# A change to a kernel

A Trainium2 kernel in raw Bass. Each change is traced through the code before it is run; then its result is given, and at the end why.

## The inputs

From the reference program:

~~~python
kernel_name = 'mk_sandwich_d1_jaxref_r4_da72ca'
_drawn_inputs = setup_inputs
def setup_inputs(seed: int=0):
    np.random.seed(seed)
    _w = jnp.asarray
    def _L0_attn_setup():
        import jax, jax.numpy as jnp
        import numpy as np
        DIM = 256
        DIM_HEAD = 64
        HEADS = DIM // DIM_HEAD
        B, N = (2, 512)
        LN_EPS = 1e-05
        RMS_EPS = 1e-08
        def _rmsnorm(x, gamma):
            d = x.shape[-1]
            norm = jnp.linalg.norm(x, axis=-1, keepdims=True) * d ** (-0.5)
            return x / jnp.maximum(norm, RMS_EPS) * gamma
        def _layernorm(x, gamma, beta):
            mu = jnp.mean(x, axis=-1, keepdims=True)
            var = jnp.var(x, axis=-1, keepdims=True)
            return (x - mu) * jax.lax.rsqrt(var + LN_EPS) * gamma + beta
        key = jax.random.key(seed)
        ks = jax.random.split(key, 8)
        s = DIM ** (-0.5)
        return {'x': jax.random.normal(ks[0], (B, N, DIM), dtype=jnp.float32), 'ln_gamma': jnp.ones((DIM,), jnp.float32), 'ln_beta': jnp.zeros((DIM,), jnp.float32), 'q_gamma': jnp.ones((DIM_HEAD,), jnp.float32), 'k_gamma': jnp.ones((DIM_HEAD,), jnp.float32), 'w_q': jax.random.normal(ks[1], (DIM, DIM), jnp.float32) * s, 'w_k': jax.random.normal(ks[2], (DIM, DIM), jnp.float32) * s, 'w_v': jax.random.normal(ks[3], (DIM, DIM), jnp.float32) * s, 'w_o': jax.random.normal(ks[4], (DIM, DIM), jnp.float32) * s, 'b_o': jnp.zeros((DIM,), jnp.float32)}
    _L0_attn_in = _L0_attn_setup()
    def _L0_ffn_setup():
        import jax, jax.numpy as jnp
        import numpy as np
        B, S, H, E = (2, 2048, 256, 8)
        SCALE = 0.5
        key = jax.random.key(seed)
        k1, k2 = jax.random.split(key)
        x = jax.random.normal(k1, (B, S, H), dtype=jnp.float32)
        gate_w = jax.random.normal(k2, (E, H), dtype=jnp.float32) * 0.02
        coeff = SCALE * (1.0 + 0.05 * jnp.arange(E, dtype=jnp.float32))
        expert_w = coeff[:, None, None] * jnp.eye(H, dtype=jnp.float32)
        return {'x': x, 'gate_w': gate_w, 'expert_w': expert_w}
    _L0_ffn_in = _L0_ffn_setup()
    _d = {'L0_attn_x': _L0_attn_in['x'], 'L0_attn_ln_gamma': _L0_attn_in['ln_gamma'], 'L0_attn_ln_beta': _L0_attn_in['ln_beta'], 'L0_attn_q_gamma': _L0_attn_in['q_gamma'], 'L0_attn_k_gamma': _L0_attn_in['k_gamma'], 'L0_attn_w_q': _L0_attn_in['w_q'], 'L0_attn_w_k': _L0_attn_in['w_k'], 'L0_attn_w_v': _L0_attn_in['w_v'], 'L0_attn_w_o': _L0_attn_in['w_o'], 'L0_attn_b_o': _L0_attn_in['b_o'], 'L0_ffn_gate_w': _L0_ffn_in['gate_w'], 'L0_ffn_expert_w': _L0_ffn_in['expert_w']}
    _x0 = _d['L0_attn_x']
    _d['L0_attn_x'] = jax.random.normal(jax.random.fold_in(jax.random.key(seed), 1), (2, 2048, 256), dtype=_x0.dtype)
    del _x0
    return _d
def setup_inputs(seed=0):
    import zlib
    import numpy as np
    out = dict(_drawn_inputs(seed))
    spreads = {'L0_attn_ln_gamma': (1.0, 0.2),
     'L0_attn_ln_beta': (0.0, 0.1),
     'L0_attn_q_gamma': (1.0, 0.2),
     'L0_attn_k_gamma': (1.0, 0.2),
     'L0_attn_b_o': (0.0, 0.1)}
    factors = {}
    for name, (base, spread) in spreads.items():
        noise = np.random.default_rng([zlib.crc32(name.encode()), seed]).standard_normal(out[name].shape)
        drawn = base * np.exp(spread * noise) if base else spread * noise
        out[name] = jnp.asarray(drawn.astype(out[name].dtype))
    for name, factor in factors.items():
        out[name] = (out[name] * factor).astype(out[name].dtype)
    return out
~~~

## The kernel

This version passes the check below. Parts that the changes do not touch are left out, as marked.

~~~python
import math
from contextlib import ExitStack
import concourse.bass as bass
from concourse import mybir
def build(nc, x, wqkvT, woT, weT, wgT, ln_gamma, ln_beta, q_gamma, k_gamma, b_o, out):
    f32, f32r, f16, u32 = mybir.dt.float32, mybir.dt.float32r, mybir.dt.float16, mybir.dt.uint32
    ALU, ACT, AX = mybir.AluOpType, mybir.ActivationFunctionType, mybir.AxisListType
    P = 128
    NB, N, D = x.shape
    DH = q_gamma.shape[0]
    H = D // DH
    KH = D // P
    NE = wgT.shape[1]
    NT = N // P
    TG = 4
    NG = NT // TG
    QB = 1024
    NQB = N // QB
    QT = QB // P
    BANK = 512
    STEPS = NQB * NT
    LAG = 3
    NEF, NEP = 2, 4
    VW = DH + 1 + DH
    VS = VW + 1
    XR = 4
    LN_EPS, RMS_EPS = 1e-5, 1e-8
# ... lines 28 to 31 left out
    with ExitStack() as ctx:
        def sb(name, shape, dt):
            return ctx.enter_context(nc.sbuf_tensor(name, shape, dt))
        def sem(name):
            return ctx.enter_context(nc.semaphore(name))
        x_all = sb("x_all", [P, NB * NT, D], f32)
        wqkv_h, wqkv_l = (sb(n, [P, KH, 3 * D], f32r) for n in ("wqkv_h", "wqkv_l"))
        wo_h, wo_l = (sb(n, [P, KH, D], f32r) for n in ("wo_h", "wo_l"))
        we_h, we_l = (sb(n, [P, KH, NE * D], f32r) for n in ("we_h", "we_l"))
        wg_h, wg_l = (sb(n, [P, KH, NE], f32r) for n in ("wg_h", "wg_l"))
        q_T = sb("q_T", [P, H * N], f16)
        k_T = sb("k_T", [P, 2, H * N], f16)
        v_mm = sb("v_mm", [P, NT * H, VS], f16)
        attn = sb("attn", [P, H * NQB * QT, DH], f32)
        lsum = sb("lsum", [P, H * NQB * QT], f32)
        e_f = sb("e_f", [P, NEF, QB], f32)
# ... lines 48 to 53 stand in the diff
        qk_n = e_f32[:, 1536:1536 + 2 * D]
        e_h32 = e_h[:, :, :].rearrange("p s n -> p (s n)")
# ... lines 56 to 66 stand in the diff
        part = sb("part", [P, 4], f32)
        st = sb("st", [P, TG, 6], f32)
        mv = sb("mv", [P, TG, 2], f32)
        var, sd, rs = (sb(n, [P, TG], f32) for n in ("var", "sd", "rs"))
        ss, nr, nm, rn = (sb(n, [P, 2 * H], f32) for n in ("ss", "nr", "nm", "rn"))
        rcol = sb("rcol", [P, 2 * H], f32)
        qn2 = sb("qn2", [P, NT, H], f32)
        qmx = sb("qmx", [P, H], f32)
# ... lines 75 to 89 stand in the diff
        ps_S = [bank(0, 2), bank(2, 2)]
        ps_O = bank(4, 4).rearrange("p (b c) -> p b c", c=BANK)[:, :, 0:2 * VW].rearrange(
            "p b (q c) -> p b q c", c=VW)
        ps_T = bank(0, 2).rearrange("p (k c) -> p k c", k=KH)
        ps_QK = [bank(2), bank(3)]
        ps_V = [bank(4)[:, 0:D], bank(5)[:, 0:D]]
        ps_TQ = bank(6).bitcast(f16)[:, 0:H * P]
# ... lines 97 to 103 stand in the diff
        raw_wqkv = raw_q[:, 0:KH * 3 * D].rearrange("p (k n) -> p k n", k=KH)
        raw_wo = raw_q[:, KH * 3 * D:KH * 4 * D].rearrange("p (k n) -> p k n", k=KH)
        raw_wg = sb("raw_wg", [P, KH, NE], f32)
# ... lines 107 to 129 stand in the diff
        s_S, s_PV, s_T3, s_Y, s_T4, s_G, s_X = sems("pe", "S PV T3 Y T4 G X")
        x_d = x.rearrange("b (t p) d -> p (b t) d", p=P)
        out_d = out.rearrange("b (t p) d -> p (b t) d", p=P)
        def spread(ap, axis, n):
            ap = ap.unsqueeze(axis)
            shape = list(ap.shape)
            shape[axis] = n
            return ap.to_broadcast(shape)
        ACT_H = set(range(0, STEPS, 2))
        block = ctx.enter_context(nc.Block())
        @block.sync
        def _(sp):
            sp.dma_start(x_all[:, 0:TG, :], x_d[:, 0:TG, :]).then_inc(s_x, 16)
            sp.dma_start(raw_wqkv, wqkvT.rearrange("(k p) n -> p k n", p=P)).then_inc(s_wq, 16)
            sp.dma_start(raw_wo, woT.rearrange("(k p) n -> p k n", p=P)).then_inc(s_wq, 16)
            with sp.Fori(1, NB * NG) as g:
                wait(sp, s_x, g * 16)
# ... lines 147 to 153 stand in the diff
        @block.gpsimd
        def _(pool):
            start_at_one(pool, "pool")
            for m in (ident, ident16):
                pool.memset(m[:, :], 0.0).then_inc(s_id, 1)
            pool.memset(ones[:, :], 1.0).then_inc(s_ones, 1)
            for e in range(NE):
                pool.memset(rank[:, e:e + 1], float(NE - e)).then_inc(s_rank, 1)
            for i in range(2 * H):
                pool.memset(rcol[:, i:i + 1], 1.0 if i < H else 1.0 / KSCALE).then_inc(s_rank, 1)
            pool.memset(v_mm[:, :, DH:DH + 1], 1.0).then_inc(s_ones, 1)
            wait(pool, s_id, 2)
            for m in (ident, ident16):
# ... lines 167 to 181 stand in the diff
            for col, src in ((gam, ln_gamma), (bet, ln_beta)):
                for k in range(KH):
                    act.dma_start(col[:, k:k + 1], src[k * P:(k + 1) * P].rearrange("(p o) -> p o", o=1)).then_inc(s_small, 16)
            for dst, src in ((gam_row, ln_gamma), (bet_row, ln_beta), (bo_row, b_o), (qg_row, q_gamma), (kg_row, k_gamma)):
                act.dma_start(dst[:, :], src.partition_broadcast(P)).then_inc(s_small, 16)
# ... lines 187 to 189 left out
            act.activation(wqkv_h[:, :, :], raw_wqkv, ACT.Copy).then_inc(s_wh, 1)
            act.activation(wo_h[:, :, :], raw_wo, ACT.Copy).then_inc(s_wh, 1)
            wait(act, s_small, 160)
            act.activation(wg_h[:, :, :], raw_wg[:, :, :], ACT.Copy).then_inc(s_wh, 1)
            act.activation(xhat[:, 0:KH, :], raw_wqkv[:, :, 2 * D:3 * D], ACT.Square, accum_out=part[:, 0:1]).then_inc(s_prepA, 1)
            act.activation(sq[:, 0:D], gam_row[:, :], ACT.Square, accum_out=part[:, 1:2]).then_inc(s_prepA, 1)
            act.activation(sq[:, D:2 * D], bet_row[:, :], ACT.Square, accum_out=part[:, 2:3]).then_inc(s_prepA, 1)
            wait(act, s_we, 16)
            act.activation(we_h[:, :, :], raw_we, ACT.Copy).then_inc(s_wh, 1)
            wait(act, s_prep, 6)
            act.activation(tmp[7], tmp[6], ACT.Sqrt).then_inc(s_prepA, 1)
            def ln_root(g):
                wait(act, s_var, g + 1)
                act.activation(sd[:, :], var[:, :], ACT.Sqrt).then_inc(s_sd, 1)
# ... lines 204 to 225 left out
            with act.Fori(0, NB) as b:
# ... lines 227 to 237 left out
                act.activation(nm[:, 0:H], bank(0)[:, 0:H], ACT.Sqrt).then_inc(s_mx, 1)
                wait(act, s_nb, 2 * b + 2)
                def exp_step(hh, h, k):
                    s = hh * STEPS + k
                    wait(act, s_S, s + 1)
                    if not (isinstance(h, int) and k < NEF):
                        wait(act, s_El, s - NEF + 1)
                    act.activation(e_f[:, k % NEF, :], ps_S[k % 2], ACT.Exp, bias=bias_of(h), scale=CESC).then_inc(s_E, 1)
                    if k in ACT_H:
                        if not (isinstance(h, int) and k < NEP):
                            wait(act, s_PV, s - NEP + 1)
                        act.activation(e_h[:, k % NEP, :], ps_S[k % 2], ACT.Exp, bias=bias_of(h), scale=CESC).then_inc(s_EhA, 1)
                def low_out(unit):
                    wait(act, s_PV, unit * NT + NT)
                    wait(act, s_Oev, 2 * unit)
                    act.activation(ov_l[:, :, :].rearrange("p (b q) d -> p b q d", q=2), ps_O[:, :, :, DH + 1:],
                                   ACT.Copy).then_inc(s_OL, 1)
                def bias_of(h):
                    return nbias[:, h:h + 1] if isinstance(h, int) else nbias[:, bass.ds(h, 1)]
                def head_act(b, h):
                    hh = b * H + h
                    for k in range(STEPS):
                        exp_step(hh, h, k)
                        if k % NT == LAG - 1 and not (isinstance(h, int) and k < NT):
                            low_out(hh * NQB + k // NT - 1)
                head_act(b, 0)
# ... lines 264 to 288 stand in the diff
            wait(dve, s_prepP, 1)
            wait(dve, s_prepA, 3)
            dve.tensor_scalar(tmp[4], part[:, 1:2], float(D), None, ALU.mult).then_inc(s_prep, 1)
            wait(dve, s_prep, 1)
            dve.tensor_tensor(tmp[5], tmp[4], part[:, 2:3], ALU.add).then_inc(s_prep, 1)
            wait(dve, s_prep, 2)
            dve.tensor_scalar(tmp[8], bank(0)[:, 0:1], 2.0, None, ALU.mult).then_inc(s_prep, 1)
            wait(dve, s_prep, 3)
            dve.tensor_tensor(tmp[9], tmp[5], tmp[8], ALU.mult).then_inc(s_prep, 1)
# ... lines 298 to 300 left out
            dve.tensor_scalar(tmp[6], tmp[10], 2.0 ** -28, None, ALU.mult).then_inc(s_prep, 1)
            wait(dve, s_small, 160)
            dve.tensor_tensor(gq[:, :], qg_row[:, :], kg_row[:, :], ALU.mult).then_inc(s_prep, 1)
            wait(dve, s_prep, 7)
            dve.tensor_reduce(tmp[0], gq[:, :], AX.X, ALU.max, apply_absolute_value=True).then_inc(s_prep, 1)
            wait(dve, s_prep, 8)
            dve.tensor_scalar(tmp[1], tmp[0], 1e-30, 1.0 / QMAX, ALU.max, ALU.mult).then_inc(s_prep, 1)
            wait(dve, s_prep, 9)
            dve.reciprocal(tmp[2], tmp[1]).then_inc(s_prep, 1)
            wait(dve, s_prepA, 4)
            dve.reciprocal(tmp[11], tmp[7]).then_inc(s_prep, 1)
# ... lines 312 to 315 left out
            dve.reciprocal(CIV, CV).then_inc(s_prep, 1)
            dve.reciprocal(tmp[3], CQ).then_inc(s_prep, 1)
            wait(dve, s_prep, 15)
            dve.tensor_scalar(CESC, tmp[3], 1.0 / (KSCALE * math.sqrt(DH)), None, ALU.mult).then_inc(s_prep, 1)
# ... lines 320 to 325 left out
            def link(ins):
                ins.then_inc(s_dve, 1)
                chain[0] += 1
            def follow():
                wait(dve, s_dve, chain[1] + chain[0])
# ... lines 331 to 386 left out
            with dve.Fori(0, NB) as b:
# ... lines 388 to 400 left out
                dve.tensor_scalar(qmD[:, :], ident[0:H, 0:H], qmT[:, 0:1], None, ALU.mult).then_inc(s_mxD, 1)
                wait(dve, s_mx, b + 1)
                dve.tensor_scalar(nbias[:, :], nm[:, 0:H], CESC, None, ALU.mult).then_inc(s_nb, 1)
                wait(dve, s_nb, 2 * b + 1)
                dve.tensor_scalar(nbias[:, :], nbias[:, :], -KSCALE * math.sqrt(DH), TOP, ALU.mult, ALU.add).then_inc(s_nb, 1)
                def parts(hh, h, k):
# ... lines 407 to 409 left out
                    if k in ACT_H:
                        wait(dve, s_EhA, hh * len(ACT_H) + k // 2 + 1)
                    else:
                        wait(dve, s_E, s + 1)
                        dve.tensor_copy(e_h[:, k % NEP, :], e_f[:, k % NEF, :]).then_inc(s_EhD, 1)
                        wait(dve, s_EhD, hh * (STEPS - len(ACT_H)) + k // 2 + 1)
                    dve.tensor_tensor(e_l[:, k % NEP, :], e_f[:, k % NEF, :], e_h[:, k % NEP, :], ALU.subtract).then_inc(s_El, 1)
                def sum_out(unit, local):
                    wait(dve, s_OL, unit + 1)
                    a = attn[:, bass.ds(local * QT, QT), :] if not isinstance(local, int) else attn[:, local * QT:local * QT + QT, :]
                    lv = lsum[:, bass.ds(local * QT, QT)] if not isinstance(local, int) else lsum[:, local * QT:local * QT + QT]
                    dve.tensor_tensor(a.rearrange("p (b q) d -> p b q d", q=2), ps_O[:, :, :, 0:DH],
                                      ov_l[:, :, :].rearrange("p (b q) d -> p b q d", q=2), ALU.add).then_inc(s_Oev, 1)
                    dve.tensor_copy(lv.rearrange("p (b q) -> p b q", q=2), ps_O[:, :, :, DH]).then_inc(s_Oev, 1)
                def head_dve(b, h):
                    hh = b * H + h
                    for k in range(STEPS):
                        if k % NT == LAG - 1 and not (isinstance(h, int) and k < NT):
                            u = k // NT - 1
                            sum_out(hh * NQB + u, h * NQB + u)
                        parts(hh, h, k)
                head_dve(b, 0)
# ... lines 432 to 537 stand in the diff
            def split_mm(dst, terms, start=True):
                n = len(terms)
                for i, (l, r) in enumerate(terms):
                    ins = pe.matmul(dst, l, r, start=(i == 0), stop=(i == n - 1))
                return ins
            wait(pe, s_ones, 1)
            wait(pe, s_prepA, 1)
            pe.matmul(bank(0)[:, 0:1], ones[:, :], part[:, 0:1], start=True, stop=True).then_inc(s_prepP, 1)
            wait(pe, s_id, 4)
            wait(pe, s_prep, 3)
            wait(pe, s_ws, 1)
            def transpose_group(g, done):
                for k in range(KH):
# ... lines 551 to 561 stand in the diff
                wait(pe, s_vl, n - 1 if t else n)
                split_mm(ps_QK[t % 2], three(t, wqkv_h, wqkv_l, 0, 2 * D))
                split_mm(ps_V[t % 2], three(t, wqkv_h, wqkv_l, 2 * D, 3 * D)).then_inc(s_P, 1)
            def transpose_qk(g, t):
# ... lines 566 to 571 left out
                for h in range(H):
                    for a in range(2):
                        ins = pe.transpose(ps_TK[:, (2 * h + a) * P:(2 * h + a + 1) * P],
                                           qk_s[:, H + h, a * DH:(a + 2) * DH], ident16[:, :])
                ins.then_inc(s_T2, 1)
            with pe.Fori(0, NB) as b:
                with pe.Fori(0, NG) as gi:
                    g = b * NG + gi
                    wait(pe, s_xh, g * TG + TG)
                    wait(pe, s_y, KH * g)
# ... lines 582 to 589 left out
                pe.transpose(bank(0)[0:H, 0:P], qmx[:, :], ident[:, :]).then_inc(s_mxT, 1)
# ... lines 591 to 595 left out
                def scores(hh, h, k):
                    s = hh * STEPS + k
                    qb, j = k // NT, k % NT
                    first = isinstance(h, int)
# ... lines 600 to 604 left out
                    for a in range(2):
# ... lines 606 to 609 left out
                        for c in range(QB // BANK):
                            at = qb * QB + c * BANK
                            qt = q_T[:, h * N + at:h * N + at + BANK] if first else q_T[:, bass.ds(h * N + at, BANK)]
                            ins = pe.matmul(ps_S[k % 2][:, c * BANK:(c + 1) * BANK], kt, qt, start=(a == 0), stop=(a == 1),
                                            skip_group_check=True)
                    nc.disable_value_cache = True
                    ins.then_inc(s_S, 1)
                def pv(hh, h, k, unit):
# ... lines 618 to 620 left out
                    if j == 0:
                        wait(pe, s_Oev, 2 * unit)
                    at = j * H + h
# ... lines 624 to 626 left out
                    for q in range(QT):
                        for e, w in ((e_h, VW), (e_l, DH + 1)):
                            ins = pe.matmul(ps_O[:, q // 2, q % 2, 0:w], e[:, k % NEP, q * P:(q + 1) * P], v(w),
# ... lines 630 to 632 left out
                    ins.then_inc(s_PV, 1)
                def head_pe(b, h):
                    hh = b * H + h
                    for k in range(STEPS):
                        scores(hh, h, k)
                        if k >= LAG:
                            pv(hh, h, k - LAG, hh * NQB + (k - LAG) // NT)
                        elif not isinstance(h, int):
                            pv(hh - 1, h - 1, STEPS + k - LAG, hh * NQB - 1)
                head_pe(b, 0)
                with pe.Fori(1, H) as h:
                    head_pe(b, h)
# ... lines 645 to 672 stand in the diff
    from concourse.bass_utils import run_bass_kernel_spmd
    def get(name):
        return np.asarray(inputs[name])
    we = get("L0_ffn_expert_w")
    arrays = {
        "x": get("L0_attn_x"),
        "wqkvT": np.concatenate([get("L0_attn_w_" + n).T for n in "qkv"], axis=1),
        "woT": get("L0_attn_w_o").T,
# ... lines 681 to 695 left out
~~~

## The check

Each version is built for the chip and then run in the instruction-level simulator with its race detector on. The run must end, and the outputs must be finite and agree with the reference within bounds. A version can fail by a data race, a semaphore race, a deadlock, NaN or inf, wrong values, a read of memory that it has not written, or a refusal by the build. The simulator fills memory that was never written with NaN and refuses most reads of bytes that still belong to an earlier tile.

## Change 1, to the kernel above

~~~diff
--- before.py
+++ after.py
@@ -48,6 +48,7 @@
         e_h, e_l = (sb(n, [P, NEP, QB], f16) for n in ("e_h", "e_l"))
         ov_l = sb("ov_l", [P, QT, DH], f32)
         y_h, y_l = (sb(n, [P, KH, TG * P], f32r) for n in ("y_h", "y_l"))
+        n_h, n_l = (sb(n, [P, KH, TG * P], f32r) for n in ("n_h", "n_l"))
         e_f32 = e_f[:, :, :].rearrange("p s n -> p (s n)")
         y_f = e_f32[:, 0:KH * TG * P].rearrange("p (k n) -> p k n", k=KH)
         sq = e_f32[:, 1024:1024 + 2 * D]
@@ -56,11 +57,18 @@
         xhat = e_h32[:, 0:2 * TG * D].bitcast(f32).rearrange("p (t d) -> p t d", d=D)
         qk_s = e_h32[:, 2048:2048 + 6 * H * DH].rearrange("p (h c) -> p h c", h=2 * H)
         q_sq = e_h32[:, 3584:3584 + 2 * D].bitcast(f32)
+        k32 = k_T[:, :, :].rearrange("p a n -> p (a n)").bitcast(f32)
+        q32 = q_T[:, :].bitcast(f32)
+        xa = q32[:, 0:TG * D].rearrange("p (t d) -> p t d", d=D)
+        xn = q32[:, TG * D:2 * TG * D].rearrange("p (t d) -> p t d", d=D)
+        xe = k32[:, 0:NT * D].rearrange("p (t d) -> p t d", d=D)
+        f_b = k32[:, NT * D:(NT + 2) * D].rearrange("p (i d) -> p i d", d=D)
         ident = sb("ident", [P, P], f32)
         ident16 = sb("ident16", [P, P], f16)
         ones = sb("ones", [P, P], f32)
         gam, bet = (sb(n, [P, KH], f32) for n in ("gam", "bet"))
-        gam_row, bet_row, bo_row = (sb(n, [P, D], f32) for n in ("gam_row", "bet_row", "bo_row"))
+        gam_row, bet_row = (e_f32[:, i * D:(i + 1) * D] for i in range(2))
+        bo_row = sb("bo_row", [P, D], f32)
         qg_row, kg_row = (sb(n, [P, DH], f32) for n in ("qg_row", "kg_row"))
         gq = sb("gq", [P, DH], f32)
         c_ = sb("c_", [P, 24], f32)
@@ -75,15 +83,14 @@
         qmT = sb("qmT", [H, 1], f32)
         qmD = sb("qmD", [H, H], f32)
         nbias = sb("nbias", [P, H], f32)
-        rl = sb("rl", [P, H, TG], f32)
+        rl = sb("rl", [P, H, NT], f32)
         gs = sb("gs", [P, TG, NE], f32)
         gm = sb("gm", [P, TG], f32)
         hot = sb("hot", [P, TG, NE], f32)
         rank = sb("rank", [P, NE], f32)
-        st2 = sb("st2", [P, 6], f32)
-        mv2 = sb("mv2", [P, 2], f32)
-        sc2 = sb("sc2", [P, 4], f32)
-        f_a, f_b = (sb(n, [P, D], f32) for n in ("f_a", "f_b"))
+        st5 = sb("st5", [P, TG, 6], f32)
+        mv5 = sb("mv5", [P, TG, 2], f32)
+        var5, sd5, rs5 = (sb(n, [P, TG], f32) for n in ("var5", "sd5", "rs5"))
         banks = ctx.enter_context(nc.psum_tensor("banks", [P, 8 * BANK], f32))
         def bank(i, n=1):
             return banks[:, i * BANK:(i + n) * BANK]
@@ -97,7 +104,8 @@
         ps_TK = bank(7).bitcast(f16)[:, 0:2 * H * P]
         ps_X = [bank(2 + i) for i in range(XR)]
         ps_Y = [bank(6), bank(7)]
-        ps_G = bank(6)[:, 0:TG * NE]
+        ps_T3 = bank(6, 2).rearrange("p (k c) -> p k c", k=KH)
+        ps_G = bank(0)[:, 0:TG * NE]
         raw_we = k_T[:, :, :].rearrange("p a n -> p (a n)").bitcast(f32)[:, 0:KH * NE * D].rearrange(
             "p (k n) -> p k n", k=KH)
         raw_q = q_T[:, :].bitcast(f32)
@@ -107,23 +115,29 @@
         CQ, CESC, CV, CIV = (c_[:, i:i + 1] for i in range(4))
         tmp = [c_[:, i:i + 1] for i in range(4, 16)]
         owned = {}
-        def sems(owner, names):
+        def sems(owner, names, first=1):
             made = [sem("s_" + n) for n in names.split()]
-            owned.setdefault(owner, []).extend(made)
+            owned.setdefault(owner, []).extend((m, first) for m in made)
             return made
+        def start_of(s):
+            return next((first for group in owned.values() for m, first in group if m is s), 0)
         def wait(eng, s, value):
-            eng.wait_ge(s, value + any(s is m for group in owned.values() for m in group))
+            eng.wait_ge(s, value + start_of(s))
         def start_at_one(eng, owner):
-            for s in owned.get(owner, []):
-                eng.sem_inc(s, 1)
+            for s, first in owned.get(owner, []):
+                eng.sem_inc(s, first)
         s_x, s_small, s_wq, s_we, s_out = (sem("s_" + n) for n in "x small wq we out".split())
         s_id, s_rank, s_ones, s_qg, s_q2 = sems("pool", "id rank ones qg q2")
+        s_at, s_xa, s_xc, s_fin = sems("pool", "at xa xc fin")
+        s_fs, = sems("pool", "fs", 2)
         s_prep, s_const, s_ws = sems("dve", "prep const ws")
         s_dve, s_var, s_xh, s_ys, s_ss, s_qkn, s_lo, s_vl, s_qe, s_qs, s_mxD, s_nb = sems(
             "dve", "dve var xh ys ss qkn lo vl qe qs mxD nb")
         s_held, = sems("dve", "held")
         s_EhD, s_El, s_Oev = sems("dve", "EhD El Oev")
-        s_c, s_at, s_al, s_var3, s_xn, s_nl, s_Xr, s_var5, s_fin = sems("dve", "c at al var3 xn nl Xr var5 fin")
+        s_c, s_rl, s_al, s_yb, s_var3, s_yn, s_xn, s_nl, s_Gr, s_c5, s_var5, s_f5 = sems(
+            "dve", "c rl al yb var3 yn xn nl Gr c5 var5 f5")
+        s_Xr, = sems("dve", "Xr", NE + 1)
         s_prepA, s_wh, s_sd, s_y, s_sq, s_vh, s_nr, s_hi, s_ke, s_mx = sems("act", "prepA wh sd y sq vh nr hi ke mx")
         s_E, s_EhA, s_OL, s_ah, s_sd3, s_nh, s_sd5 = sems("act", "E EhA OL ah sd3 nh sd5")
         s_prepP, s_T, s_P, s_T2, s_mxT, s_mxB = sems("pe", "prepP T P T2 mxT mxB")
@@ -147,7 +161,7 @@
                 sp.dma_start(x_all[:, bass.ds(g * TG, TG), :], x_d[:, bass.ds(g * TG, TG), :]).then_inc(s_x, 16)
             with sp.Fori(0, NB) as b:
                 with sp.Fori(0, NG) as g:
-                    wait(sp, s_fin, (b * NG + g) * TG + TG)
+                    wait(sp, s_fin, b * NG + g + 1)
                     sp.dma_start(out_d[:, bass.ds((b * NG + g) * TG, TG), :],
                                  x_all[:, bass.ds((b * NG + g) * TG, TG), :]).then_inc(s_out, 16)
             wait(sp, s_out, NB * NG * 16)
@@ -167,15 +181,66 @@
                 pool.affine_select(out=m[:, :], in_=m[:, :], compare_op=ALU.not_equal, fill=1.0, base=0,
                                    pattern=[[-1, P]], channel_multiplier=1).then_inc(s_id, 1)
             wait(pool, s_const, 1)
-            with pool.Fori(0, NB * NG) as g:
-                for t in range(TG):
-                    n = g * TG + t
-                    qv = qk_n[:, 0:D].rearrange("p (h d) -> p h d", h=H)
-                    wait(pool, s_qkn, n + 1)
-                    pool.tensor_tensor(qv, qv, spread(gq[:, :], 1, H), ALU.mult).then_inc(s_qg, 1)
-                    wait(pool, s_qg, n + 1)
-                    wait(pool, s_qs, n)
-                    pool.tensor_tensor(q_sq[:, :], qk_n[:, 0:D], qk_n[:, 0:D], ALU.mult).then_inc(s_q2, 1)
+            with pool.Fori(0, NB) as b:
+                with pool.Fori(0, NG) as gi:
+                    for t in range(TG):
+                        n = (b * NG + gi) * TG + t
+                        qv = qk_n[:, 0:D].rearrange("p (h d) -> p h d", h=H)
+                        wait(pool, s_qkn, n + 1)
+                        pool.tensor_tensor(qv, qv, spread(gq[:, :], 1, H), ALU.mult).then_inc(s_qg, 1)
+                        wait(pool, s_qg, n + 1)
+                        wait(pool, s_qs, n)
+                        pool.tensor_tensor(q_sq[:, :], qk_n[:, 0:D], qk_n[:, 0:D], ALU.mult).then_inc(s_q2, 1)
+                def normalise(gi):
+                    tiles = bass.ds(gi * TG, TG)
+                    wait(pool, s_T3, b * NG + gi)
+                    pool.tensor_tensor(xa.rearrange("p t (h d) -> p h t d", h=H),
+                                       attn[:, :, :].rearrange("p (h t) d -> p h t d", h=H)[:, :, tiles, :],
+                                       spread(rl[:, :, tiles], 3, DH), ALU.mult).then_inc(s_at, 1)
+                def keep_x(gi):
+                    g = b * NG + gi
+                    wait(pool, s_xn, g * TG + TG)
+                    pool.tensor_copy(xe[:, bass.ds(gi * TG, TG), :], xn).then_inc(s_xc, 1)
+                def residual(gi):
+                    g = b * NG + gi
+                    y = y_f[:, :, :].rearrange("p k (t d) -> p (k t) d", d=D)
+                    wait(pool, s_yn, g * TG + TG)
+                    xg = x_all[:, bass.ds(g * TG, TG), :]
+                    pool.tensor_tensor(xg, xg, y, ALU.add).then_inc(s_xa, 1)
+                def expert_sum(gi, t):
+                    n = (b * NG + gi) * TG + t
+                    xt = xe[:, bass.ds(gi * TG + t, 1), :].rearrange("p o d -> p (o d)")
+                    wait(pool, s_Xr, n * NE + NE)
+                    pool.tensor_tensor(xt, xt, f_b[:, t % 2, :], ALU.add).then_inc(s_fs, 1)
+                def finish(gi):
+                    g = b * NG + gi
+                    wait(pool, s_f5, g * TG + TG)
+                    xg = x_all[:, bass.ds(g * TG, TG), :]
+                    pool.tensor_tensor(xg, xg, xe[:, bass.ds(gi * TG, TG), :], ALU.add).then_inc(s_fin, 1)
+                def c_pool(gi, first=False, last=False):
+                    for t in range(TG):
+                        expert_sum(gi, t)
+                        if t == 1 and not last:
+                            residual(gi + 1)
+                        if t == 1 and not first:
+                            finish(gi - 1)
+                        if t == 2 and not last:
+                            keep_x(gi + 1)
+                wait(pool, s_rl, 2 * b + 2)
+                wait(pool, s_Oev, 2 * (b * H * NQB + H * NQB))
+                wait(pool, s_S, (b * H + H) * STEPS)
+                normalise(0)
+                normalise(1)
+                residual(0)
+                keep_x(0)
+                c_pool(0, first=True)
+                normalise(2)
+                with pool.Fori(1, NG - 2) as gi:
+                    c_pool(gi)
+                    normalise(gi + 2)
+                c_pool(NG - 2)
+                c_pool(NG - 1, last=True)
+                finish(NG - 1)
         @block.scalar
         def _(act):
             start_at_one(act, "act")
@@ -264,25 +329,39 @@
                 with act.Fori(1, H) as h:
                     head_act(b, h)
                 low_out(b * H * NQB + H * NQB - 1)
-                def c_part(g, part_):
-                    if part_ == 0:
-                        wait(act, s_T3, g + 1)
-                        wait(act, s_X, g * TG * XR)
-                        act.activation(y_h[:, :, :], ps_T, ACT.Copy).then_inc(s_ah, 1)
-                    elif part_ == 2:
-                        wait(act, s_var3, 2 * g + 1)
-                        act.activation(sd[:, :], var[:, :], ACT.Sqrt).then_inc(s_sd3, 1)
-                        wait(act, s_var3, 2 * g + 2)
-                        act.activation(sd[:, :], var[:, :], ACT.Sqrt).then_inc(s_sd3, 1)
-                        wait(act, s_T4, g + 1)
-                        act.activation(y_h[:, :, :], ps_T, ACT.Copy).then_inc(s_nh, 1)
-                with act.Fori(0, NG) as gi:
+                def front_act(g):
+                    wait(act, s_T3, g + 1)
+                    wait(act, s_Y, 2 * g)
+                    act.activation(y_h[:, :, :], ps_T3, ACT.Copy).then_inc(s_ah, 1)
+                def root3(g, i):
+                    wait(act, s_var3, 2 * g + i + 1)
+                    act.activation(sd[:, :], var[:, :], ACT.Sqrt).then_inc(s_sd3, 1)
+                def high_n(g):
+                    wait(act, s_T4, g + 1)
+                    wait(act, s_X, g * TG * XR)
+                    act.activation(n_h[:, :, :], ps_T, ACT.Copy).then_inc(s_nh, 1)
+                def root5(g):
+                    wait(act, s_var5, g + 1)
+                    act.activation(sd5[:, :], var5[:, :], ACT.Sqrt).then_inc(s_sd5, 1)
+                def c_act(gi, first=False, last=False):
                     g = b * NG + gi
-                    for p_ in range(4):
-                        c_part(g, p_)
-                    for t in range(TG):
-                        wait(act, s_var5, g * TG + t + 1)
-                        act.activation(sc2[:, 1:2], sc2[:, 0:1], ACT.Sqrt).then_inc(s_sd5, 1)
+                    if not last:
+                        front_act(g + 1)
+                    if not first:
+                        root5(g - 1)
+                    if not last:
+                        root3(g + 1, 0)
+                        root3(g + 1, 1)
+                        high_n(g + 1)
+                front_act(b * NG)
+                root3(b * NG, 0)
+                root3(b * NG, 1)
+                high_n(b * NG)
+                c_act(0, first=True)
+                with act.Fori(1, NG - 1) as gi:
+                    c_act(gi)
+                c_act(NG - 1, last=True)
+                root5(b * NG + NG - 1)
         @block.vector
         def _(dve):
             start_at_one(dve, "dve")
@@ -432,106 +511,171 @@
                 with dve.Fori(1, H) as h:
                     head_dve(b, h)
                 sum_out(b * H * NQB + H * NQB - 1, H * NQB - 1)
-                c_body = 4 + 2 * (2 * TG + 1) + TG + 1 + 6 + 5 * TG
-                with dve.Fori(0, NG) as gi:
-                    g = b * NG + gi
-                    cn = [0]
-                    def clink(ins):
-                        ins.then_inc(s_c, 1)
-                        cn[0] += 1
-                    def cfollow():
-                        wait(dve, s_c, g * c_body + cn[0])
-                    wait(dve, s_Oev, 2 * (b * H * NQB + H * NQB))
-                    clink(dve.reciprocal(rl[:, :, :], lsum[:, :].rearrange("p (h t) -> p h t", h=H)[:, :, bass.ds(gi * TG, TG)]))
-                    cfollow()
-                    clink(dve.tensor_scalar(rl[:, :, :], rl[:, :, :], CIV, None, ALU.mult))
-                    cfollow()
-                    dve.tensor_tensor(xhat[:, :, :].rearrange("p t (h d) -> p h t d", h=H),
-                                      attn[:, :, :].rearrange("p (h t) d -> p h t d", h=H)[:, :, bass.ds(gi * TG, TG), :],
-                                      spread(rl[:, :, :], 3, DH), ALU.mult).then_inc(s_at, 1)
+                dve.reciprocal(rl[:, :, :], lsum[:, :].rearrange("p (h t) -> p h t", h=H)).then_inc(s_rl, 1)
+                wait(dve, s_rl, 2 * b + 1)
+                dve.tensor_scalar(rl[:, :, :], rl[:, :, :], CIV, None, ALU.mult).then_inc(s_rl, 1)
+                class Chain:
+                    def __init__(self, s, per):
+                        self.s, self.per = s, per
+                    def begin(self, g):
+                        self.g, self.n = g, 0
+                    def link(self, ins):
+                        ins.then_inc(self.s, 1)
+                        self.n += 1
+                    def follow(self):
+                        wait(dve, self.s, self.g * self.per + self.n)
+                front = Chain(s_c, 2 * (2 * TG + 1) + 5)
+                last5 = Chain(s_c5, 2 * TG + 1)
+                y = y_f[:, :, :].rearrange("p k (t d) -> p (k t) d", d=D)
+                def x_tile(g, t):
+                    return x_all[:, bass.ds(g * TG + t, 1), :].rearrange("p o d -> p (o d)")
+                def xe_tile(gi, t):
+                    return xe[:, bass.ds(gi * TG + t, 1), :].rearrange("p o d -> p (o d)")
+                def low_attention(g):
                     wait(dve, s_ah, g + 1)
-                    dve.tensor_tensor(y_l[:, :, :], ps_T, y_h[:, :, :].bitcast(f32), ALU.subtract).then_inc(s_al, 1)
-                    y = y_f[:, :, :].rearrange("p k (t d) -> p (k t) d", d=D)
+                    dve.tensor_tensor(y_l[:, :, :], ps_T3, y_h[:, :, :].bitcast(f32), ALU.subtract).then_inc(s_al, 1)
+                def variances(src):
+                    for t in range(TG):
+                        front.link(dve.bn_stats(st[:, t, :], src(t)))
+                    front.follow()
+                    dve.sem_inc(s_held, 1)
+                    for t in range(TG):
+                        front.link(dve.bn_aggr(mv[:, t, :], st[:, t, :]))
+                    front.follow()
+                    dve.tensor_scalar(var[:, :], mv[:, :, 1], LN_EPS, None, ALU.add).then_inc(s_var3, 1)
+                def projected(g):
+                    front.begin(g)
+                    wait(dve, s_xa, g)
                     for i in range(2):
                         wait(dve, s_Y, 2 * g + i + 1)
-                        clink(dve.tensor_tensor(y[:, 2 * i:2 * i + 2, :], ps_Y[i].rearrange("p (t d) -> p t d", d=D),
-                                                spread(bo_row[:, :], 1, 2), ALU.add))
-                    cfollow()
-                    def cstats(src):
-                        for t in range(TG):
-                            clink(dve.bn_stats(st[:, t, :], src(t)))
-                        cfollow()
-                        dve.sem_inc(s_held, 1)
-                        for t in range(TG):
-                            clink(dve.bn_aggr(mv[:, t, :], st[:, t, :]))
-                        cfollow()
-                    xs = lambda t: x_all[:, bass.ds(g * TG + t, 1), :].rearrange("p o d -> p (o d)")
-                    cstats(lambda t: y[:, t, :])
-                    dve.tensor_scalar(var[:, :], mv[:, :, 1], LN_EPS, None, ALU.add).then_inc(s_var3, 1)
+                        dve.tensor_tensor(y[:, 2 * i:2 * i + 2, :], ps_Y[i].rearrange("p (t d) -> p t d", d=D),
+                                          spread(bo_row[:, :], 1, 2), ALU.add).then_inc(s_yb, 1)
+                    wait(dve, s_yb, 2 * g + 2)
+                    variances(lambda t: y[:, t, :])
+                def normal_y(g):
                     wait(dve, s_sd3, 2 * g + 1)
-                    clink(dve.reciprocal(rs[:, :], sd[:, :]))
-                    cfollow()
-                    for t in range(TG):
-                        clink(dve.tensor_scalar(y[:, t, :], y[:, t, :], mv[:, t, 0:1], rs[:, t:t + 1], ALU.subtract, ALU.mult))
-                    cfollow()
-                    xg = x_all[:, bass.ds(g * TG, TG), :]
-                    clink(dve.tensor_tensor(xg, xg, y, ALU.add))
-                    cfollow()
-                    cstats(xs)
-                    dve.tensor_scalar(var[:, :], mv[:, :, 1], LN_EPS, None, ALU.add).then_inc(s_var3, 1)
+                    front.link(dve.reciprocal(rs[:, :], sd[:, :]))
+                    front.follow()
+                    for t in range(TG):
+                        dve.tensor_scalar(y[:, t, :], y[:, t, :], mv[:, t, 0:1], rs[:, t:t + 1], ALU.subtract,
+                                          ALU.mult).then_inc(s_yn, 1)
+                def second_stats(g):
+                    wait(dve, s_xa, g + 1)
+                    wait(dve, s_yn, g * TG + TG)
+                    variances(lambda t: x_tile(g, t))
+                def normal_x(g):
                     wait(dve, s_sd3, 2 * g + 2)
-                    clink(dve.reciprocal(rs[:, :], sd[:, :]))
-                    cfollow()
-                    for t in range(TG):
-                        dve.tensor_scalar(xhat[:, t, :], xs(t), mv[:, t, 0:1], rs[:, t:t + 1], ALU.subtract, ALU.mult).then_inc(s_xn, 1)
+                    front.link(dve.reciprocal(rs[:, :], sd[:, :]))
+                    front.follow()
+                    wait(dve, s_T4, g)
+                    wait(dve, s_xc, g)
+                    for t in range(TG):
+                        dve.tensor_scalar(xn[:, t, :], x_tile(g, t), mv[:, t, 0:1], rs[:, t:t + 1], ALU.subtract,
+                                          ALU.mult).then_inc(s_xn, 1)
+                def low_n(g):
                     wait(dve, s_nh, g + 1)
-                    dve.tensor_tensor(y_l[:, :, :], ps_T, y_h[:, :, :].bitcast(f32), ALU.subtract).then_inc(s_nl, 1)
-                    wait(dve, s_G, g + 1)
-                    clink(dve.tensor_copy(gs[:, :, :], ps_G.rearrange("p (t e) -> p t e", e=NE)))
-                    cfollow()
-                    clink(dve.tensor_reduce(gm[:, :], gs[:, :, :], AX.X, ALU.max))
-                    cfollow()
+                    dve.tensor_tensor(n_l[:, :, :], ps_T, n_h[:, :, :].bitcast(f32), ALU.subtract).then_inc(s_nl, 1)
+                GATE = 6
+                def choose(g):
+                    own = Chain(s_Gr, GATE)
+                    own.begin(g)
                     bc = lambda a: spread(a, 2, NE)
                     rk = spread(rank[:, :], 1, TG)
-                    clink(dve.tensor_tensor(hot[:, :, :], gs[:, :, :], bc(gm[:, :]), ALU.is_equal))
-                    cfollow()
-                    clink(dve.tensor_tensor(hot[:, :, :], hot[:, :, :], rk, ALU.mult))
-                    cfollow()
-                    clink(dve.tensor_reduce(gm[:, :], hot[:, :, :], AX.X, ALU.max))
-                    cfollow()
-                    clink(dve.tensor_tensor(hot[:, :, :], rk, bc(gm[:, :]), ALU.is_equal))
-                    cfollow()
-                    for t in range(TG):
-                        m = (g * TG + t) * NE
-                        for e in range(NE):
-                            if e % 2 == 0:
-                                wait(dve, s_X, (g * TG + t) * XR + e // 2 + 1)
-                            if e >= 2:
-                                wait(dve, s_Xr, m + e - 1)
-                            a = (f_a, f_b)[e % 2]
-                            src, w = ps_X[e // 2][:, (e % 2) * D:(e % 2) * D + D], hot[:, t, e:e + 1]
-                            if e == 1:
-                                wait(dve, s_fin, g * TG + t)
-                                dve.tensor_scalar(a[:, :], src, w, None, ALU.mult).then_inc(s_Xr, 1)
-                            else:
-                                dve.scalar_tensor_tensor(out=a[:, :], in0=src, scalar=w, in1=xhat[:, t, :] if e == 0 else a[:, :],
-                                                         op0=ALU.mult, op1=ALU.add).then_inc(s_Xr, 1)
-                        wait(dve, s_Xr, m + NE)
-                        clink(dve.tensor_tensor(f_a[:, :], f_a[:, :], f_b[:, :], ALU.add))
-                        cfollow()
-                        clink(dve.bn_stats(st2[:, :], f_a[:, :]))
-                        cfollow()
-                        dve.sem_inc(s_held, 1)
-                        clink(dve.bn_aggr(mv2[:, :], st2[:, :]))
-                        cfollow()
-                        dve.tensor_scalar(sc2[:, 0:1], mv2[:, 1:2], LN_EPS, None, ALU.add).then_inc(s_var5, 1)
-                        wait(dve, s_sd5, g * TG + t + 1)
-                        clink(dve.reciprocal(sc2[:, 2:3], sc2[:, 1:2]))
-                        cfollow()
-                        clink(dve.tensor_scalar(f_b[:, :], f_a[:, :], mv2[:, 0:1], sc2[:, 2:3], ALU.subtract, ALU.mult))
-                        cfollow()
-                        dve.tensor_tensor(xs(t), xs(t), f_b[:, :], ALU.add).then_inc(s_fin, 1)
-                    assert cn[0] == c_body, (cn[0], c_body)
+                    wait(dve, s_G, g + 1)
+                    wait(dve, s_Xr, g * TG * NE)
+                    own.link(dve.tensor_copy(gs[:, :, :], ps_G.rearrange("p (t e) -> p t e", e=NE)))
+                    own.follow()
+                    own.link(dve.tensor_reduce(gm[:, :], gs[:, :, :], AX.X, ALU.max))
+                    own.follow()
+                    own.link(dve.tensor_tensor(hot[:, :, :], gs[:, :, :], bc(gm[:, :]), ALU.is_equal))
+                    own.follow()
+                    own.link(dve.tensor_tensor(hot[:, :, :], hot[:, :, :], rk, ALU.mult))
+                    own.follow()
+                    own.link(dve.tensor_reduce(gm[:, :], hot[:, :, :], AX.X, ALU.max))
+                    own.follow()
+                    own.link(dve.tensor_tensor(hot[:, :, :], rk, bc(gm[:, :]), ALU.is_equal))
+                    own.follow()
+                    assert own.n == GATE
+                def select(g, gi, t):
+                    m = (g * TG + t) * NE
+                    if t == 0:
+                        wait(dve, s_xc, g + 1)
+                    for e in range(NE):
+                        if e % 2 == 0:
+                            wait(dve, s_X, (g * TG + t) * XR + e // 2 + 1)
+                        if e >= 2:
+                            wait(dve, s_Xr, m + e - 1)
+                        src, w = ps_X[e // 2][:, (e % 2) * D:(e % 2) * D + D], hot[:, t, e:e + 1]
+                        fb = f_b[:, t % 2, :]
+                        if e == 1:
+                            wait(dve, s_fs, g * TG + t - 1)
+                            dve.tensor_scalar(fb, src, w, None, ALU.mult).then_inc(s_Xr, 1)
+                        else:
+                            a = xe_tile(gi, t) if e % 2 == 0 else fb
+                            dve.scalar_tensor_tensor(out=a, in0=src, scalar=w, in1=a, op0=ALU.mult,
+                                                     op1=ALU.add).then_inc(s_Xr, 1)
+                def sum_stats(g, gi, t):
+                    wait(dve, s_fs, g * TG + t + 1)
+                    if t == 0:
+                        last5.begin(g)
+                    last5.link(dve.bn_stats(st5[:, t, :], xe_tile(gi, t)))
+                def sum_variances(g):
+                    last5.follow()
+                    dve.sem_inc(s_held, 1)
+                    for t in range(TG):
+                        last5.link(dve.bn_aggr(mv5[:, t, :], st5[:, t, :]))
+                    last5.follow()
+                    dve.tensor_scalar(var5[:, :], mv5[:, :, 1], LN_EPS, None, ALU.add).then_inc(s_var5, 1)
+                def normal_sum(g, gi):
+                    wait(dve, s_sd5, g + 1)
+                    last5.link(dve.reciprocal(rs5[:, :], sd5[:, :]))
+                    last5.follow()
+                    for t in range(TG):
+                        dve.tensor_scalar(xe_tile(gi, t), xe_tile(gi, t), mv5[:, t, 0:1], rs5[:, t:t + 1], ALU.subtract,
+                                          ALU.mult).then_inc(s_f5, 1)
+                def c_dve(gi, first=False, last=False):
+                    g = b * NG + gi
+                    if not last:
+                        low_attention(g + 1)
+                    choose(g)
+                    select(g, gi, 0)
+                    if not first:
+                        last5.begin(g - 1)
+                        last5.n = TG - 1
+                        sum_stats(g - 1, gi - 1, TG - 1)
+                        sum_variances(g - 1)
+                    if not last:
+                        projected(g + 1)
+                    select(g, gi, 1)
+                    if not first:
+                        normal_sum(g - 1, gi - 1)
+                    if not last:
+                        normal_y(g + 1)
+                    sum_stats(g, gi, 0)
+                    select(g, gi, 2)
+                    if not last:
+                        second_stats(g + 1)
+                    sum_stats(g, gi, 1)
+                    if not last:
+                        normal_x(g + 1)
+                    select(g, gi, 3)
+                    sum_stats(g, gi, 2)
+                    if not last:
+                        low_n(g + 1)
+                g0 = b * NG
+                low_attention(g0)
+                projected(g0)
+                normal_y(g0)
+                second_stats(g0)
+                normal_x(g0)
+                low_n(g0)
+                c_dve(0, first=True)
+                with dve.Fori(1, NG - 1) as gi:
+                    c_dve(gi)
+                c_dve(NG - 1, last=True)
+                sum_stats(g0 + NG - 1, NG - 1, TG - 1)
+                sum_variances(g0 + NG - 1)
+                normal_sum(g0 + NG - 1, NG - 1)
         @block.tensor
         def _(pe):
             start_at_one(pe, "pe")
@@ -551,11 +695,9 @@
                     for t in range(TG):
                         ins = pe.transpose(ps_T[:, k, t * P:(t + 1) * P], xhat[:, t, k * P:(k + 1) * P], ident[:, :])
                 ins.then_inc(done, 1)
-            def three(t, w_h, w_l, c0, c1):
+            def three(t, w_h, w_l, c0, c1, a_h=y_h, a_l=y_l):
                 tok = slice(t * P, (t + 1) * P)
-                return ([(y_h[:, k, tok], w_h[:, k, c0:c1]) for k in range(KH)]
-                        + [(y_l[:, k, tok], w_h[:, k, c0:c1]) for k in range(KH)]
-                        + [(y_h[:, k, tok], w_l[:, k, c0:c1]) for k in range(KH)])
+                return [(a[:, k, tok], w[:, k, c0:c1]) for a, w in ((a_h, w_h), (a_l, w_h), (a_h, w_l)) for k in range(KH)]
             def project(g, t):
                 n = g * TG + t
                 wait(pe, s_qkn, n - 1 if t else n)
@@ -645,28 +787,57 @@
                 for k in range(STEPS - LAG, STEPS):
                     pv(b * H + H - 1, H - 1, k, b * H * NQB + H * NQB - 1)
                 wait(pe, s_ws, 4)
-                with pe.Fori(0, NG) as gi:
-                    g = b * NG + gi
+                def attention_T(g):
                     wait(pe, s_at, g + 1)
-                    wait(pe, s_E, (b * H + H) * STEPS)
-                    wait(pe, s_Oev, 2 * (b * H * NQB + H * NQB))
-                    transpose_group(g, s_T3)
+                    wait(pe, s_yb, 2 * g)
+                    for k in range(KH):
+                        for t in range(TG):
+                            ins = pe.transpose(ps_T3[:, k, t * P:(t + 1) * P],
+                                               xa[:, t, k * P:(k + 1) * P], ident[:, :])
+                    ins.then_inc(s_T3, 1)
+                def project_attention(g):
                     wait(pe, s_al, g + 1)
                     for i in range(2):
                         for t in range(2 * i, 2 * i + 2):
                             ins = split_mm(ps_Y[i][:, (t % 2) * D:(t % 2 + 1) * D], three(t, wo_h, wo_l, 0, D))
                         ins.then_inc(s_Y, 1)
+                def norm_T(g):
                     wait(pe, s_xn, g * TG + TG)
-                    transpose_group(g, s_T4)
+                    wait(pe, s_Gr, g * 6)
+                    for k in range(KH):
+                        for t in range(TG):
+                            ins = pe.transpose(ps_T[:, k, t * P:(t + 1) * P],
+                                               xn[:, t, k * P:(k + 1) * P], ident[:, :])
+                    ins.then_inc(s_T4, 1)
+                def gate(g):
                     wait(pe, s_nl, g + 1)
                     for t in range(TG):
-                        ins = split_mm(ps_G[:, t * NE:(t + 1) * NE], three(t, wg_h, wg_l, 0, NE))
+                        ins = split_mm(ps_G[:, t * NE:(t + 1) * NE], three(t, wg_h, wg_l, 0, NE, n_h, n_l))
                     ins.then_inc(s_G, 1)
-                    for t in range(TG):
-                        for c in range(XR):
-                            if t:
-                                wait(pe, s_Xr, (g * TG + t - 1) * NE + 2 * c + 2)
-                            split_mm(ps_X[c], three(t, we_h, we_l, c * BANK, (c + 1) * BANK)).then_inc(s_X, 1)
+                def experts(g, t):
+                    for c in range(XR):
+                        wait(pe, s_Xr, (g * TG + t) * NE - NE + 2 * c + 2)
+                        split_mm(ps_X[c], three(t, we_h, we_l, c * BANK, (c + 1) * BANK, n_h, n_l)).then_inc(s_X, 1)
+                def c_pe(gi, last=False):
+                    g = b * NG + gi
+                    if not last:
+                        attention_T(g + 1)
+                    gate(g)
+                    experts(g, 0)
+                    if not last:
+                        project_attention(g + 1)
+                    for t in range(1, TG):
+                        experts(g, t)
+                    if not last:
+                        norm_T(g + 1)
+                wait(pe, s_E, (b * H + H) * STEPS)
+                wait(pe, s_Oev, 2 * (b * H * NQB + H * NQB))
+                attention_T(b * NG)
+                project_attention(b * NG)
+                norm_T(b * NG)
+                with pe.Fori(0, NG - 1) as gi:
+                    c_pe(gi)
+                c_pe(NG - 1, last=True)
 def kernel(**inputs):
     import numpy as np
     import concourse.bacc as bacc
~~~

### Trace

1. Hunks in order.
- Buffers: `n_h, n_l` added; `xa, xn` view `q_T`; `xe, f_b` view `k_T`; `gam_row, bet_row` move into `e_f`; `rl` grows to [P,H,NT]; `st5, mv5, var5, sd5, rs5` added; `ps_T3` takes banks 6-7 and `ps_G` bank 0.
- Semaphores: `sems` gains a start value (2 for `s_fs`, 9 for `s_Xr`); new or moved ones include `s_at, s_xa, s_xc, s_fin, s_rl, s_yb, s_yn, s_Gr, s_c5, s_f5`.
- SP waits one `s_fin` per group.
- Pool gets normalise, residual, keep_x, expert_sum and finish.
- ACT and DVE are pipelined over groups; the old DVE C body with its opening `s_Oev` wait is gone.
- PE is pipelined likewise.

2. Does SBUF still fit? Bytes per partition: x_all 32768, wqkv 12288, wo 4096, we 32768, wg 128, q_T 16384, k_T 32768, v_mm 64*130*2 = 16640, attn 16384, lsum 256, e_f 8192, e_h and e_l 16384, ov_l 2048, y pair 8192, n pair 8192. That is 207488. The identities and ones add 1280, bo_row 1024, and qg/kg/gq 768, giving 210560. The small tensors (c_ 96, part 16, st 96, mv 32, three roots 48, ss group 128, rcol 32, qn2 256, qmx/qmT/qmD/nbias 52, rl 256, gs/gm/hot/rank 304, st5 group 176, raw_wg 64, gam/bet 16) add 1572. The total is 212132, against about 208 KiB. Rounding the small ones up to 32 bytes adds about 250. It fits.

3. Do the views overlap? `xa` is q32 floats 0-1023 and `xn` 1024-2047, of 4096. `xe` is k32 0-4095 and `f_b` 4096-4607, of 8192. `gam_row, bet_row` are e_f floats 0-511, while the Square instructions write `sq` at 1024-1535. DVE takes `wait(dve, s_prepA, 3)` after those reads. These are disjoint or ordered.

4. Start values: `select` at g=0, t=0, e=1 waits `s_fs` for -1+2 = 1, met by the initial 2. t=1 also passes, and t=2 needs 3, the sum of tile 0, which shares `f_b` slot 0. `experts(0,0)`, c=0 waits for -8+2+9 = 3, met by 9; c=3 needs 9, also met. On tile 1, c=0 needs 11: two selections from bank 2. The counts hold.

5. When may Pool overwrite `q_T` and `k_T`? `wait(pool, s_S, (b * H + H) * STEPS)` is 4*32 = 128 at b=0 and 256 at b=1, the count of all score steps. `s_Oev` at 16 per batch covers attn. `wait(pool, s_rl, 2 * b + 2)` covers the scaled `rl`. DVE reaches `xn` only after `s_ah`, hence after Pool's `s_at`. Closed.

6. Could the pipeline deadlock? At gi=0, PE issues T3(1), gate(0), experts(0,0), then `project_attention(1)`, which needs `s_al` = 2. DVE does `low_attention(1)` first, after ACT's `front_act(1)`, which needs T3 and `s_Y` >= 2. Pool has already run `normalise(1)`, which waits only for T3 = 1. In the middle, `normalise(gi+2)` waits for T3(g+1), issued at the head of that PE trip. `residual(gi+1)` needs `normal_y(g+1)`, which DVE issues before `sum_stats(g,gi,0)`. `keep_x(gi+1)` at t=2 needs `normal_x(g+1)`, issued after select 2. In the last trip every g+1 part is guarded by `last`. No cycle appears.

7. PSUM banks: can gate writes in bank 0 meet DVE or ACT reads of `ps_T`? `gate` waits `s_nl`, after low_n, itself after `s_nh`. `norm_T(g+1)` waits `s_Gr` = 6(g+1), all six links of `choose(g)`. T3(g+1) waits `s_yb` = 2(g+1), both reads of banks 6-7. For `n_h`, `high_n` waits `s_X` for 16 per group. Bank use is ordered.

8. Chains: front counts 9+9 links plus two reciprocals = 20, while the constructor gives 2*(2*4+1)+5 = 23. Is this a mismatch? `variances` links 4+4 = 8, not 9, since the var op increments `s_var3`. Two calls give 16, plus 2 reciprocals = 18. The expression 2*(2*TG+1)+5 must be checked for precedence: 2*9+5 = 23. So `s_c` gains 18 per group, yet `follow` at group 1 asks for 23+4 = 27 where the count is 18+4 = 22.

9. Is anything else incrementing `s_c`? 9. Search for other increments of `s_c`: the y adds increment `s_yb`, the scalings `s_yn` and `s_xn`. Only 18 links per group exist. At g=0 the waits are 4, 8, 9, 13, 17, 18 and all hold. At g=1 the first `follow` wants 27 while DVE, the only incrementer, has issued 22. It would stop there for ever. `last5` is sound: 4+4+1 = 9 = 2*TG+1.

10. What happened to the waits of the removed block? It opened with `wait(dve, s_Oev, 2 * (b * H * NQB + H * NQB))` ahead of its reciprocal. Now the DVE sequence is `sum_out(b * H * NQB + H * NQB - 1, H * NQB - 1)` followed at once by `dve.reciprocal(rl[:, :, :], lsum...)`. The last line of `sum_out` is `dve.tensor_copy(lv..., ps_O[:, :, :, DH]).then_inc(s_Oev, 1)`. At b=0, local=7, it writes lsum columns 56-63, and the reciprocal reads columns 0-63. Does program order close that? The Trainium skill's VectorE page says the DRAIN does not make a same-engine read-after-write safe without a semaphore; a following read of the tail was measured stale. Pool's and PE's `s_Oev` waits do not hold DVE, and the `s_rl` wait stands after the read. Nothing orders the read after columns 56-63 land.

11. Next-batch reuse, briefly: the q path of batch 1 passes through Pool's multiply, queued behind `finish(NG - 1)`. The lines that evacuate into `q_T` and `k_T` are left out, so nothing more is claimed. For the output, `s_fin` = g+1 is counted once per group and SP matches.

12. Weighing: two faults stand. The unordered `lsum` read occurs in batch 0 as phase C opens, on every schedule. The stop on `s_c` comes later, in `projected(1)` inside `c_dve(0)`, after one whole front group. The detector is on while the program runs, so the earlier access should be reported before the hang is reached. If the detector let same-engine accesses pass, the hang would be the outcome. The forecast is a data race on `lsum`, with deadlock as the alternative.

Verdict before the run: it fails with a data race (chance of passing: 2 in 100).

### Result

The version failed with a data race.

~~~text
RaceCondition: Single-core race (core 0)
READ(lsum) without proper synchronization with prior op WRITE(lsum) which is DVE instruction #426, but this READ is only synchronized with DVE instructions through #424.
Prior Instruction I-5431 : DVE TensorCopy out=[dt.float32@lsum_set+56:[[64, 128], [1, 8]]] in=[dt.float32@banks_set+2112:[[4096, 128], [512, 4], [129, 2]]]  update:S[s_Oev]++1
Current Instruction I-5432 : DVE Reciprocal out=[dt.float32@rl_set:[[64, 128], [1, 64]]] in=[dt.float32@lsum_set:[[64, 128], [1, 64]]]  update:S[s_rl]++1
~~~

## Trying a fix

Step 10 found it: DVE TensorCopy I-5431 (#426) writes `lsum` columns 56-63, while Reciprocal I-5432 is synchronized only through #424. DVE must wait for the batch's last `s_Oev`. Step 9's mismatch, 23 against 18 on `s_c`, is mended too.

~~~diff
--- before.py
+++ after.py
@@ -512,4 +512,5 @@
                     head_dve(b, h)
                 sum_out(b * H * NQB + H * NQB - 1, H * NQB - 1)
+                wait(dve, s_Oev, 2 * (b * H * NQB + H * NQB))
                 dve.reciprocal(rl[:, :, :], lsum[:, :].rearrange("p (h t) -> p h t", h=H)).then_inc(s_rl, 1)
                 wait(dve, s_rl, 2 * b + 1)
@@ -525,5 +526,5 @@
                     def follow(self):
                         wait(dve, self.s, self.g * self.per + self.n)
-                front = Chain(s_c, 2 * (2 * TG + 1) + 5)
+                front = Chain(s_c, 2 * (2 * TG + 1))
                 last5 = Chain(s_c5, 2 * TG + 1)
                 y = y_f[:, :, :].rearrange("p k (t d) -> p (k t) d", d=D)
~~~

Eight units per batch give 16 increments of `s_Oev`, so the restored wait covers I-5431 and is always reachable. With 18 per group, the first `follow` of group 1 asks for 22 above the start value, exactly what is issued. No buffer grows. The remaining risk is a hidden fault at the seams between batches, where phase A reuses `q_T`, `k_T` and `e_f` by lines left out; the printed dependencies appear to order it. Chance of passing: 84 in 100.

The patched version passed the check.

The run confirms that the program passes with both patched lines; neither was tested alone, so the stop on `s_c` was never seen, and the patched version was not run on a chip. The patch cures both faults: the new wait orders the copy before the read, and the constant matches the links. The wait could equally stand at the end of `sum_out`, at the cost of one per call.

## Why change 1 failed

The Trainium skill's VectorE page gives the rule: the DRAIN does not make a same-engine read-after-write safe. Before the change, the removed block's `s_Oev` wait stood on DVE ahead of its reciprocal. The order is missing on a chip too; whether any of the 8 columns would come back stale there was not tried.

The second rule: a `follow` that multiplies a group index by a constant asks for exactly the links issued so far only if that constant equals the increments of one group; too large a constant stops the engine, and too small a one lets it pass early.

The trace in hindsight. Step 10 decided it, naming the writer, the reader, the columns and the removed wait.

Step 8 contains one false count, "9+9 links plus two reciprocals = 20". Each `variances` call links 4+4 = 8, so the total is 16+2 = 18, which the same step then reaches.

The second fault in steps 8 and 9 is real by the code, and the patched version removes it. The hang itself is not run, since the race stopped the program first, as step 12 ranked it. Step 2's finding that the buffers fit is borne out: the program was built and ran. Step 11 left unseen lines undecided; the patched version passed with them as they are.

To carry over. When a block is replaced, list the waits it contained and check that each producer it guarded is still ordered before its consumer, by a wait on the consuming engine for that producer or for something that itself comes after it, or, where both are on one engine, by an explicit drain between them, even when producer and consumer are neighbours on DVE. For a counted chain, recount the increments per trip against the constant.
